# A change to a kernel

A Trainium2 kernel in Tile for eight cores. Each change is traced through the code before it is run; then its result is given, and at the end why.

## The inputs

From the reference program:

~~~python
kernel_name = 'mk_xattn_seq_d2_seqx_r8_557a71'
~~~

The reference program's inputs, by name, type and shape, before any split over the cores:

~~~text
x: bfloat16 [2, 512, 160]
ctx_2048: bfloat16 [2, 154, 256]
fside_S_0: bfloat16 [512]
L0_xattn_W_q: bfloat16 [160, 160]
L0_xattn_W_k: bfloat16 [256, 160]
L0_xattn_W_v: bfloat16 [256, 160]
L0_xattn_W_k_ip: bfloat16 [256, 160]
L0_xattn_W_v_ip: bfloat16 [256, 160]
L0_xattn_W_out: bfloat16 [160, 160]
L0_xattn_b_out: bfloat16 [160]
L1_xattn_a1_wq: bfloat16 [160, 1280]
L1_xattn_a1_wk: bfloat16 [160, 1280]
L1_xattn_a1_wv: bfloat16 [160, 1280]
L1_xattn_a1_wo: bfloat16 [1280, 160]
L1_xattn_a1_bo: bfloat16 [160]
L1_xattn_a2_wq: bfloat16 [160, 1280]
L1_xattn_a2_wk: bfloat16 [256, 1280]
L1_xattn_a2_wv: bfloat16 [256, 1280]
L1_xattn_a2_wo: bfloat16 [1280, 160]
L1_xattn_a2_bo: bfloat16 [160]
L1_xattn_ff_w1: bfloat16 [160, 1280]
L1_xattn_ff_b1: bfloat16 [1280]
L1_xattn_ff_w2: bfloat16 [640, 160]
L1_xattn_ff_b2: bfloat16 [160]
L1_xattn_ln1_g: bfloat16 [160]
L1_xattn_ln1_b: bfloat16 [160]
L1_xattn_ln2_g: bfloat16 [160]
L1_xattn_ln2_b: bfloat16 [160]
L1_xattn_ln3_g: bfloat16 [160]
L1_xattn_ln3_b: bfloat16 [160]
~~~

## The kernel

This version passes the check below. Parts that the changes do not touch are left out, as marked.

~~~python
import math
import concourse.bass as bass
from concourse import mybir
BF = mybir.dt.bfloat16
F32 = mybir.dt.float32
ACTF = mybir.ActivationFunctionType
ALU = mybir.AluOpType
AX = mybir.AxisListType
GROUPS = [list(range(8))]
# ... lines 10 to 15 stand in the diff
        "x": ("core_a", grp, None),
        "ctx_2048": ("core_a", None, None),
        "fside_S_0": (grp,),
        "L1_xattn_a1_wq": (None, grp),
# ... lines 20 to 23 left out
class Kernel:
    def __init__(self, tc, ins, outs, pool, psum):
        self.tc, self.nc, self.ins, self.out = tc, tc.nc, ins, outs[0]
        self.pool, self.psum = pool, psum
        self.run_pool = None
        self.t = {}
    def sb(self, name, shape, dtype=BF):
        t = (self.run_pool or self.pool).tile(list(shape), dtype, name=name)
        self.t[name] = t
        return t
    def big(self):
        return self.psum.tile([128, 1024], F32, name="big", tag="big", bufs=2)
    def sm(self, dtype=F32):
        n = 512 if dtype == F32 else 1024
        return self.psum.tile([128, n], dtype, name="sm", tag="sm", bufs=2)
    def pre(self):
        return self.psum.tile([128, 512], F32, name="pre", tag="pre", bufs=1)
    def after(self, inst, earlier):
        self.tc.add_manual_dep(inst.ins, earlier.ins.name,
                               mybir.DependencyInfo(mybir.DependencyClass.NoSync, mybir.DependencyReason.SCHED_ONLY),
                               reason="engine order")
    def warm(self, n, src):
        ps = self.pre()
        for _ in range(n):
            self.nc.tensor.matmul(ps[:], self.t["fill"][:, 0:128], src, start=True, stop=True)
    def acc(self):
        return self.psum.tile([128, 512], F32, name="acc", tag="acc", bufs=1)
    def acopy(self, out, in_):
        self.nc.scalar.copy(out, in_)
    def vcopy(self, out, in_):
        self.nc.vector.tensor_copy(out=out, in_=in_)
    def gcopy(self, out, in_):
        self.nc.gpsimd.tensor_copy(out=out, in_=in_)
    def rsqrt(self, out, in_, scale, half_ln, eps=None):
        kw = {} if eps is None else dict(bias=eps)
        self.nc.scalar.activation(out=out, in_=in_, func=ACTF.Ln, scale=scale, **kw)
        self.nc.scalar.activation(out=out, in_=out, func=ACTF.Exp, scale=-0.5, bias=half_ln)
    def load(self):
        nc, sb = self.nc, self.sb
        I = lambda n: self.ins[n]
        L0 = lambda n: self.ins["L0_xattn_" + n]
        L1 = lambda n: self.ins["L1_xattn_" + n]
        k80 = lambda ap: ap.rearrange("(p k) n -> p k n", p=80)
        e128 = lambda ap: ap.rearrange("(p k) n -> p k n", p=128)
        k128 = lambda ap: ap.rearrange("(k p) n -> p k n", p=128)
        def ld(eng, name, shape, src):
            t = sb(name, shape)
            eng.dma_start(out=t[:], in_=src)
        sp, act, g = nc.sync, nc.scalar, nc.gpsimd
        ld(sp, "ctx", [77, 2, 256], I("ctx_2048")[0].rearrange("(k p) e -> p k e", p=77))
        ld(act, "x", [128, 160], I("x")[0])
        ld(sp, "W_k", [128, 2, 160], e128(L0("W_k")[:, :]))
        ld(act, "W_q", [80, 2, 160], k80(L0("W_q")[:, :]))
        ld(sp, "W_v", [128, 2, 160], e128(L0("W_v")[:, :]))
        ld(act, "W_k_ip", [128, 2, 160], e128(L0("W_k_ip")[:, :]))
        nc.scalar.preload_act_table_set("natural_log_exp_and_others")
        ld(sp, "W_v_ip", [128, 2, 160], e128(L0("W_v_ip")[:, :]))
        ld(sp, "W_out", [80, 2, 160], k80(L0("W_out")[:, :]))
        for nm in ("wq", "wk"):
            t = sb("a1_" + nm, [80, 2, 384])
            sp.dma_start(out=t[:, :, 0:320], in_=k80(L1("a1_" + nm)[:, :]))
        ld(sp, "a1_wv", [80, 2, 320], k80(L1("a1_wv")[:, :]))
        ld(sp, "a2_wk", [128, 2, 1280], e128(L1("a2_wk")[:, :]))
        ld(sp, "a2_wv", [128, 2, 1280], e128(L1("a2_wv")[:, :]))
        t = sb("a1_wo", [128, 3, 160])
        sp.dma_start(out=t[:, 0:2, :], in_=k128(L1("a1_wo")[0:256, :]))
        sp.dma_start(out=t[0:64, 2, :], in_=L1("a1_wo")[256:320, :])
        ld(sp, "a2_wq", [80, 2, 1280], k80(L1("a2_wq")[:, :]))
        ld(sp, "a2_wo", [128, 10, 160], k128(L1("a2_wo")[:, :]))
        t = sb("ff_w1", [81, 2, 1280])
        sp.dma_start(out=t[0:80], in_=k80(L1("ff_w1")[:, :]))
        sp.dma_start(out=t[80:81, 1, :], in_=L1("ff_b1")[:].unsqueeze(0))
        ld(sp, "ff_w2", [128, 5, 160], L1("ff_w2")[:, :].rearrange("(p m) n -> p m n", p=128))
    def load_small(self, part):
        nc, sb, t, g = self.nc, self.sb, self.t, self.nc.gpsimd
        L1 = lambda n: self.ins["L1_xattn_" + n]
        row = lambda ap: ap[:].unsqueeze(0)
        if part == 0:
            mask = sb("mask", [128, 1])
            g.dma_start(out=mask[:], in_=self.ins["fside_S_0"][:].unsqueeze(1))
            brow = sb("brow", [1, 4, 160])
            g.dma_start(out=brow[:, 0, :], in_=row(self.ins["L0_xattn_b_out"]))
        lnp = sb(f"lnp{part}", [80, 2 + 2 * part, 2])
        names = ("ln1_g", "ln1_b") if part == 0 else ("ln2_g", "ln2_b", "ln3_g", "ln3_b")
        for k, nm in enumerate(names):
            g.dma_start(out=lnp[:, k, :], in_=L1(nm)[:].rearrange("(p k) -> p k", p=80))
        if part == 1:
            for k, nm in enumerate(("a1_bo", "a2_bo", "ff_b2")):
                g.dma_start(out=t["brow"][:, k + 1, :], in_=row(L1(nm)))
    def band(self, name, shape, width, base, pattern):
# ... lines 114 to 117 left out
        g.affine_select(out=t[:], in_=t[:], compare_op=ALU.is_ge, fill=0.0, base=base, pattern=pattern,
                        channel_multiplier=1)
        g.affine_select(out=t[:], in_=t[:], compare_op=ALU.is_ge, fill=0.0, base=width - 1 - base, pattern=neg,
                        channel_multiplier=-1)
        return t
    def consts(self):
        nc, sb, g, v = self.nc, self.sb, self.nc.gpsimd, self.nc.vector
        fill = sb("fill", [128, 512])
        v.memset(fill[:], 0.0)
        self.warm(WARM0, fill[:])
        ident = sb("ident", [128, 128])
        g.memset(ident[:], 0.0)
        g.affine_select(out=ident[:], in_=ident[:], compare_op=ALU.not_equal, fill=1.0, base=0,
                        pattern=[[-1, 128]], channel_multiplier=1)
        hm = self.band("hm", [128, 16], 8, 0, [[-8, 16]])
        jm = sb("jm", [128, 4], F32)
        v.tensor_reduce(out=jm[:], in_=hm[:].rearrange("p (g j) -> p j g", j=4), axis=AX.X, op=ALU.add)
        qm4 = sb("qm4", [128, 1], F32)
        v.tensor_reduce(out=qm4[:], in_=hm[:, 0::5], axis=AX.X, op=ALU.add)
        self.band("b32", [128, 4], 32, 0, [[-32, 4]])
        self.band("b22", [128, 4], 22, 0, [[-32, 4]])
        self.band("m80", [80, 20], 4, 0, [[-4, 20]])
        self.band("b26", [128, 4], 26, 0, [[-32, 4]])
        b26f = sb("b26f", [128, 4], F32)
        v.tensor_copy(out=b26f[:], in_=self.t["b26"][:])
        t = sb("VXA", [128, 20, 13])
        v.memset(t[:, :, 8:9], 1.0)
        zrow = sb("zrow", [1, 320])
        v.memset(zrow[:], 0.0)
        ones = sb("ones", [128, 128])
        v.memset(ones[:], 1.0)
        self.eps = sb("eps", [128, 1], F32)
        v.memset(self.eps[:], 1e-5)
        self.half_ln = sb("half_ln", [128, 1], F32)
        v.memset(self.half_ln[:], 10 * math.log(2.0))
        self.shift = sb("shift", [128, 1], F32)
        v.memset(self.shift[:], -SHIFT)
    def consts_late(self):
        sb, g = self.sb, self.nc.gpsimd
        self.b4 = self.nc.partition_id() & 4
        self.maskf = sb("maskf", [128, 1], F32)
        self.gcopy(self.maskf[:], self.t["mask"][:])
        self.lnpf = sb("lnpf", [80, 6, 2], F32)
        self.gcopy(self.lnpf[:, 0:2, :], self.t["lnp0"][:])
        t = sb("V2A", [128, 20, 65])
# ... lines 163 to 168 stand in the diff
        g.memset(t[:], 0.0)
        t = sb("nT3", [81, 2, 128])
        g.memset(t[:], 1.0)
        for nm in ("a1_wq", "a1_wk"):
            self.gcopy(self.t[nm][:, :, 320:384], self.t[nm][:, :, 256:320])
        self.load_small(1)
        self.gcopy(self.lnpf[:, 2:6, :], self.t["lnp1"][:])
    def consts_safe(self):
        sb, g = self.sb, self.nc.gpsimd
        sel = sb("sel", [128, 20, 128])
        g.memset(sel[:], 0.0)
        g.affine_select(out=sel[:], in_=sel[:], compare_op=ALU.not_equal, fill=1.0, base=0,
# ... lines 181 to 183 left out
        g.affine_select(out=selB[:, 0:4], in_=selB[:, 0:4], compare_op=ALU.not_equal, fill=1.0, base=0,
                        pattern=[[-1, 4], [-4, 4], [0, 32]], channel_multiplier=1)
        g.affine_select(out=selB[:, 4], in_=selB[:, 4], compare_op=ALU.not_equal, fill=1.0, base=-16,
# ... lines 187 to 189 left out
        g.affine_select(out=selB2[:], in_=selB2[:], compare_op=ALU.not_equal, fill=1.0, base=0,
# ... lines 191 to 193 left out
    def prep0(self):
        nc, sb, t = self.nc, self.sb, self.t
        mm = nc.tensor.matmul
        ident = t["ident"]
        ps = self.sm()
        for e in range(2):
            o = ps[:, 164 * e:164 * e + 164]
            c0 = t["ctx"][:, 0, e::2]
            c1 = t["ctx"][:, 1, e::2]
            mm(o[:, 4:81], c0, ident[0:77, 0:77], start=True, stop=True)
            mm(o[:, 81:154], c1, ident[0:77, 0:73], start=True, stop=True)
            mm(o[:, 0:4], c1, ident[0:77, 73:77], start=True, stop=True)
            mm(o[:, 154:164], c1, ident[0:77, 63:73], start=True, stop=True)
        cT = sb("ctxT", [128, 2, 164])
        self.vcopy(cT[:].rearrange("p e c -> p (e c)"), ps[:, 0:328])
        KT = sb("KT", [128, 2, 164])
        psK = self.big()
        for o, w, a, b in ((0, "W_k", 4, 164), (160, "W_k_ip", 0, 4)):
            for kc in range(2):
                mm(psK[:, o:o + b - a], t[w][:, kc, 0:128], cT[:, kc, a:b], start=kc == 0, stop=kc == 1)
        for o, w, a, b in ((164, "W_k", 4, 164), (324, "W_k_ip", 0, 4)):
            for kc in range(2):
                for j in range(4):
                    mm(psK[32 * j:32 * j + 32, o:o + b - a], t[w][:, kc, 128:160], cT[:, kc, a:b],
                       start=kc == 0, stop=kc == 1)
        self.acopy(KT[:].rearrange("p a b -> p (a b)"), psK[:, 0:328])
        psQ = self.big()
        pt = self.sm(BF)
        for k in range(2):
            nc.tensor.transpose(pt[0:80, 128 * k:128 * k + 128], t["x"][:, k::2], ident[:])
        xT = sb("xT", [80, 2, 128])
        self.vcopy(xT[:].rearrange("p a b -> p (a b)"), pt[0:80, 0:256])
        for kc in range(2):
            mm(psQ[:, 0:128], t["W_q"][:, kc, 0:128], xT[:, kc, :], start=kc == 0, stop=kc == 1)
        for kc in range(2):
            for j in range(4):
                mm(psQ[32 * j:32 * j + 32, 128:256], t["W_q"][:, kc, 128:160], xT[:, kc, :],
                   start=kc == 0, stop=kc == 1)
# ... lines 232 to 237 stand in the diff
        nc.scalar.mul(QM[:, 3, :], psQ[:, 0:128], t["jm"][:, 3:4])
        nc.scalar.mul(QM4[:], psQ[:, 128:256], t["qm4"][:])
        nc.vector.tensor_tensor(out=QX[:], in0=bq(32, 128, 4), in1=bj(32, 4), op=ALU.mult)
        for nm, c in (("KI", 0), ("KI4", 1)):
            o = sb(nm, [128, 4, 4])
            nc.gpsimd.tensor_tensor(out=o[:], in0=KT[:, c, 160:164].unsqueeze(1).broadcast_to([128, 4, 4]),
                                    in1=t["b32"][:].unsqueeze(2).broadcast_to([128, 4, 4]), op=ALU.mult)
    def persistent(self, f):
# ... lines 246 to 346 stand in the diff
        mT = self.run_pool.tile([128, 128], BF, name="mT", tag="mT", bufs=1)
        self.vcopy(mT[:], ps[:, 0:128])
        return mT
    def layer_norm_T(self, ps, k, out):
        nc, sb = self.nc, self.sb
# ... lines 352 to 358 left out
        nc.vector.tensor_scalar(out=xh[:], in0=ps, scalar1=mv[:, 0:1], scalar2=rs[:], op0=ALU.subtract, op1=ALU.mult)
        pt = [self.sm(BF), self.sm(BF)]
        for kc in range(2):
            self.gate = nc.tensor.transpose(pt[kc][0:80, 0:128], xh[:, kc::2], self.t["ident"][:])
        g = lambda kc: self.lnpf[:, 2 * k, kc:kc + 1]
        b = lambda kc: self.lnpf[:, 2 * k + 1, kc:kc + 1]
        nc.vector.tensor_scalar(out=out[0:80, 0, :], in0=pt[0][0:80, 0:128], scalar1=g(0), scalar2=b(0),
                                op0=ALU.mult, op1=ALU.add)
        nc.scalar.activation(out=out[0:80, 1, :], in_=pt[1][0:80, 0:128], func=ACTF.Identity, bias=b(1), scale=g(1))
    def split_residual(self, ps, k):
        hi = self.sb(f"hi{k}", [128, 160])
        lo = self.sb(f"lo{k}", [128, 160])
        self.acopy(hi[:], ps)
        self.nc.vector.tensor_tensor(out=lo[:], in0=ps, in1=hi[:], op=ALU.subtract)
        return hi, lo
    def open_residual(self, res, bias):
        mm = self.nc.tensor.matmul
        o = self.acc()[:, 0:160]
        for n, r in enumerate(res):
            mm(o, self.t["ident"][:], r[:], start=n == 0, stop=False)
        mm(o, self.t["ones"][0:1, :], self.t["brow"][:, bias, :], start=False, stop=False)
        return o
    def head_sums(self, o, n, A, B, B4, ra, rb, rb4):
        mm = self.nc.tensor.matmul
# ... lines 383 to 390 left out
    def layer0(self, safe):
        nc, sb, t = self.nc, self.sb, self.t
        mm = nc.tensor.matmul
        scale = 8 ** -0.5
        flat = lambda a: a.rearrange("p a b -> p (a b)")
        def kt(h, a, b):
            if h < 16:
                return t["KT"][32 * (h // 4):32 * (h // 4) + 32, 0, a:b]
            return t["KT"][32 * (h - 16):32 * (h - 16) + 32, 1, a:b]
        def qm(h):
            r = slice(32 * (h // 4), 32 * (h // 4) + 32)
            return t["QM"][r, h % 4, :] if h < 16 else t["QM4"][32 * (h - 16):32 * (h - 16) + 32, :]
        if safe:
            for j in range(5):
                hs = range(j, 16, 4) if j < 4 else range(16, 20)
                qb = (self.big(), self.big())
                for g, h in enumerate(hs):
# ... lines 408 to 416 left out
        ekw = dict(func=ACTF.Exp, scale=scale)
        def scores_a(o, g):
            r = slice(32 * g, 32 * g + 32) if g < 4 else slice(0, 32)
            mm(o, t["KT"][r, g // 4, 0:128], flat(t["QM"][r] if g < 4 else t["QX"][:]), start=True, stop=not safe)
            if safe:
                for j in range(4):
                    mm(o[:, 128 * j:128 * j + 128], t["sel"][:, 4 * g + j, :], mT[:], start=False, stop=j == 3)
        def scores_b(o, hs, sel):
            for g, h in enumerate(hs):
                mm(o[32 * g:32 * g + 32, :], kt(h, 128, 160), qm(h), start=True, stop=not safe)
            if safe:
                mm(o, t["selB"][:, sel].rearrange("p a b -> p (a b)"), mT[:], start=False, stop=True)
        SA = [self.big(), self.big()]
# ... lines 430 to 435 stand in the diff
        nc.scalar.activation(out=flat(EB[:]), in_=SB[:, 0:512], **ekw)
        nc.scalar.activation(out=flat(EA[:, 8:16, :]), in_=SA[1][:], **ekw)
        S4 = self.sm()
        scores_a(S4[:], 4)
# ... lines 440 to 449 stand in the diff
        WB = sb("WB", [128, 4, 128])
        WB4 = sb("WB4", [128, 128])
        q22 = lambda g: slice(32 * g, 32 * g + 22)
        for gp in range(2):
            ps = self.big()
            ea = flat(EA[:, 8 * gp:8 * gp + 8, :])
            for k in range(2):
                g = 2 * gp + k
                o = ps[:, 512 * k:512 * k + 512]
                mm(o, GA[:, 0:128], ea[:, 512 * k:512 * k + 512], start=True, stop=False)
                mm(o, GB[q22(g), 0:128], flat(EB[q22(g), :, :]), start=False, stop=True)
            nc.vector.tensor_tensor(out=flat(WA[:, 8 * gp:8 * gp + 8, :]), in0=ps[:], in1=ea, op=ALU.mult)
        psR = self.sm()
        self.head_sums(psR, 13, EA, EB, EB4, t["VXA"], t["VXB"], t["VX4"])
        R = sb("R", [128, 20, 13], F32)
# ... lines 465 to 470 stand in the diff
        mm(S4B[:, 192:208], t["QM4"][:], flat(t["KI4"][:]), start=True, stop=True)
        ipsc = sb("ipsc", [128, 80], F32)
        nc.scalar.mul(ipsc[:], S4B[:, 128:208], 2 * scale)
        ps = self.sm()
        ea = flat(EA[:, 16:20, :])
        mm(ps[:], GA[:, 0:128], ea, start=True, stop=False)
        for j in range(4):
            mm(ps[:, 128 * j:128 * j + 128], t["GX"][:, j, :], EB4[:], start=False, stop=j == 3)
        nc.vector.tensor_tensor(out=flat(WA[:, 16:20, :]), in0=ps[:], in1=ea, op=ALU.mult)
        ps = self.sm()
        for g in range(4):
            mm(ps[32 * g:32 * g + 32, :], GA[:, 128:160], flat(EA[:, 4 * g:4 * g + 4, :]), start=True, stop=False)
        for g in range(4):
            mm(ps[32 * g:32 * g + 32, :], GB[q22(g), 128:160], flat(EB[q22(g), :, :]), start=False, stop=True)
        nc.vector.tensor_tensor(out=flat(WB[:]), in0=ps[:], in1=flat(EB[:]), op=ALU.mult)
        ps = self.sm()
        for j in range(4):
            mm(ps[32 * j:32 * j + 32, 0:128], GA[:, 128:160], EA[:, 16 + j, :], start=True, stop=False)
# ... lines 489 to 513 stand in the diff
        self.rsqrt(rn[:], ss[:], 1.0, 0.0)
        b4 = lambda a: a[:].unsqueeze(2).broadcast_to([128, 20, 4])
        v4 = lambda a: a[:].rearrange("p (h n) -> p h n", n=4)
        sem = sb("sem", [128, 80], F32)
        nc.vector.tensor_tensor(out=v4(sem), in0=R[:, :, 9:13], in1=b4(rn), op=ALU.mult)
        fu = sb("fu", [128, 80], F32)
        nc.vector.tensor_tensor(out=fu[:], in0=ipsc[:], in1=sem[:], op=ALU.add)
        if safe:
            m4 = sb("m4", [128, 20], F32)
            nc.vector.tensor_reduce(out=m4[:], in_=v4(fu), axis=AX.X, op=ALU.max)
            nc.vector.tensor_tensor(out=v4(fu), in0=v4(fu), in1=b4(m4), op=ALU.subtract)
# ... lines 525 to 529 left out
        nc.vector.reciprocal(out=r4[:], in_=s4)
        pp = sb("pp", [128, 80])
        nc.vector.scalar_tensor_tensor(out=v4(pp), in0=v4(e4), scalar=self.maskf[:], in1=b4(r4),
                                       op0=ALU.mult, op1=ALU.mult)
        pt = self.sm(BF)
        nc.tensor.transpose(pt[0:80, 0:128], pp[:], t["ident"][:])
        pT = sb("pT", [80, 128])
        self.vcopy(pT[:], pt[0:80, 0:128])
        mm(x1, pT[:], t["VW"][:], start=False, stop=True)
        return x1
    def attn1(self, safe, x1):
        nc, sb, t, tc = self.nc, self.sb, self.t, self.tc
# ... lines 542 to 555 stand in the diff
        V1 = t["V1"]
        def project(p):
            for dst, w, cp in ((KT, "a1_wk", self.vcopy), (QT, "a1_wq", self.acopy if p == 0 else self.vcopy)):
                ps = self.sm()
                for kc in range(2):
# ... lines 561 to 573 stand in the diff
            for p in range(3):
                for rt in range(4):
                    for j in range(2 if p < 2 else 1):
                        ps = self.sm()
                        r = slice(64 * j, 64 * j + 64)
                        mm(ps[:], QT[r, p, 128 * rt:128 * rt + 128], KT[r, p, :], start=True, stop=True)
                        nc.vector.tensor_reduce(out=t["mrow"][:, 4 * (2 * p + j) + rt:4 * (2 * p + j) + rt + 1],
                                                in_=ps[:], axis=AX.X, op=ALU.max, negate=True)
            mT = self.max_to_rows()
        def sub_max(o, h, r0=0, n=4):
            if safe:
                for rt in range(n):
                    mm(o[:, 128 * rt:128 * rt + 128], t["sel"][:, 4 * h + r0 + rt, :], mT[:], start=False, stop=rt == n - 1)
        E1 = sb("E1", [128, 2, 4, 2, 512])
        E4 = sb("E4", [128, 2, 2, 2, 256])
# ... lines 589 to 603 stand in the diff
                r = slice(64 * (c % 2), 64 * (c % 2) + 64)
                o = ps[:, 512 * (c % 2) + 256 * (c // 2):512 * (c % 2) + 256 * (c // 2) + 256]
                mm(o, KT[r, 2, 128 * c:128 * c + 128], QT[r, 2, 256 * rh:256 * rh + 256], start=True, stop=not safe)
                sub_max(o, 4, 2 * rh, 2)
            nc.scalar.activation(out=E4[:, rh].rearrange("p a b r -> p (a b r)"), in_=ps[:], **ekw)
        def pv(h, e, r0, n):
            ps = self.sm()
            for rt in range(n):
                for c in range(4):
                    mm(ps[:, 65 * rt:65 * rt + 65], e(c, r0 + rt), V1[:, c, h, :], start=c == 0, stop=c == 3)
            o = ps[:, 0:65 * n].rearrange("p (r d) -> p r d", d=65)
            rc = self.recs[:, 20 + 4 * h + r0:20 + 4 * h + r0 + n]
            nc.vector.reciprocal(out=rc, in_=o[:, :, 64])
            nc.vector.tensor_tensor(out=O1[:, r0:r0 + n, h, :], in0=o[:, :, 0:64],
                                    in1=rc.unsqueeze(2).broadcast_to([128, n, 64]), op=ALU.mult)
        def flip(p, r0, n, cp):
            w = 128 if p < 2 else 64
            pt = self.sm(BF)
            for rt in range(n):
                nc.tensor.transpose(pt[0:w, 128 * rt:128 * rt + 128],
                                    O1[:, r0 + rt, 2 * p:2 * p + w // 64, :].rearrange("p h d -> p (h d)"), t["ident"][:])
            cp(O1T[0:w, p, 128 * r0:128 * r0 + 128 * n], pt[0:w, 0:128 * n])
        def out_proj(ps, q, p):
            w = 128 if p < 2 else 64
            for k in range(2):
# ... lines 629 to 653 stand in the diff
        for q in range(2):
            mm(W[q][:, 0:320], t["zrow"][:, 0:128], t["zrow"][:], start=True, stop=False)
            for p in range(2):
                out_proj(W[q], q, p)
        for q in range(2):
            pv(4, lambda c, rt: E4[:, q, c % 2, c // 2, 128 * (rt - 2 * q):128 * (rt - 2 * q) + 128], 2 * q, 2)
            flip(2, 2 * q, 2, self.vcopy if q else self.acopy)
# ... lines 661 to 673 stand in the diff
        return x2
    def attn2(self, safe, x2):
        nc, sb, t = self.nc, self.sb, self.t
        mm = nc.tensor.matmul
        nT = sb("nT2", [80, 2, 128])
        self.layer_norm_T(x2, 1, nT)
        res = self.split_residual(x2, 1)
        QT = sb("QT2", [128, 10, 128])
        KT, V2A, V2B = t["KT2"], t["V2A"], t["V2B"]
        for q in range(3):
            pr = range(4 * q, min(10, 4 * q + 4))
            ps = self.sm()
            for n, p in enumerate(pr):
# ... lines 687 to 689 left out
            (self.acopy if q % 2 else self.vcopy)(
                QT[:, 4 * q:4 * q + len(pr), :].rearrange("p a b -> p (a b)"), ps[:, 0:128 * len(pr)])
        if safe:
            for p in range(10):
                ps = self.big()
                for j in range(2):
                    r = slice(64 * j, 64 * j + 64)
                    mm(ps[:, 512 * j:512 * j + 154], QT[r, p, :], KT[r, p, 0:154], start=True, stop=True)
# ... lines 698 to 703 left out
        ekw = dict(func=ACTF.Exp, scale=0.125, **({} if safe else dict(bias=self.shift[:])))
        for k, (p0, n) in enumerate(((0, 4), (4, 4), (8, 2))):
            ps = self.big()
            for p in range(p0, p0 + n):
                for j in range(2):
                    r = slice(64 * j, 64 * j + 64)
                    o = ps[:, 512 * j + 128 * (p - p0):512 * j + 128 * (p - p0) + 128]
                    mm(o, KT[r, p, 0:128], QT[r, p, :], start=True, stop=not safe)
                    if safe:
                        mm(o, t["sel"][:, 2 * p + j, :], mT[:], start=False, stop=True)
            nc.scalar.activation(out=EA[:, :, p0:p0 + n, :].rearrange("p j i r -> p j (i r)"),
                                 in_=ps[:].rearrange("p (a b) -> p a b", a=2)[:, :, 0:128 * n], **ekw)
            b0, nb = p0 // 2, n // 2
            ps = self.sm()
            for i in range(b0, b0 + nb):
                o = ps[:, 128 * (i - b0):128 * (i - b0) + 128]
                for k in range(4):
                    r = slice(64 * (k % 2), 64 * (k % 2) + 64)
                    mm(o[32 * k:32 * k + 32, :], KT[r, 2 * i + k // 2, 128:160], QT[r, 2 * i + k // 2, :],
                       start=True, stop=not safe)
                if safe:
                    mm(o, t["selB2"][:, i].rearrange("p a b -> p (a b)"), mT[:], start=False, stop=True)
            nc.scalar.activation(out=EB[:, b0:b0 + nb, :].rearrange("p i r -> p (i r)"), in_=ps[:, 0:128 * nb], **ekw)
        O2 = sb("O2", [128, 20, 64])
        O2T = sb("O2T", [128, 10, 128])
        x3 = self.open_residual(res, 2)
        for i in range(5):
            ps = self.sm()
            mm(ps[:, 0:260], EB[:, i, :], V2B[:, i].rearrange("p a b -> p (a b)"), start=True, stop=False)
            for k in range(4):
                h = 4 * i + k
                mm(ps[:, 65 * k:65 * k + 65], EA[:, h % 2, h // 2, :], V2A[:, h, :], start=False, stop=k == 3)
            pv = ps[:, 0:260].rearrange("p (r d) -> p r d", d=65)
            rc = self.recs[:, 40 + 4 * i:44 + 4 * i]
            nc.vector.reciprocal(out=rc, in_=pv[:, :, 64])
            nc.vector.tensor_tensor(out=O2[:, 4 * i:4 * i + 4, :], in0=pv[:, :, 0:64],
                                    in1=rc.unsqueeze(2).broadcast_to([128, 4, 64]), op=ALU.mult)
            pt = self.sm(BF)
# ... lines 742 to 749 left out
    def ffn(self, x3):
        nc, sb, t, tc = self.nc, self.sb, self.t, self.tc
        mm = nc.tensor.matmul
        nT = t["nT3"]
        self.layer_norm_T(x3, 2, nT)
        res = self.split_residual(x3, 2)
        h = []
        for part in (1, 0):
            ps = self.big()
# ... lines 759 to 766 left out
        for c in (slice(0, 384), slice(384, 640)):
            nc.scalar.activation(out=gl[:, c], in_=h[0][:, c], func=ACTF.Gelu)
            nc.vector.tensor_tensor(out=act[:, c], in0=h[1][:, c], in1=gl[:, c], op=ALU.mult)
        x4 = self.open_residual(res, 3)
# ... lines 771 to 773 left out
        self.vcopy(ob[:], x4)
        allo = sb("allo", [128, 1280])
        with tc.collective(replica_groups=GROUPS, shared_outs=[allo[:]], sems=1) as cc:
            (recv,) = cc.sems
            inc = cc.remote_dma_broadcast_einops(allo[:], ob[:], remote_sem=recv,
                                                 repeat="R (a b) f -> S (R a) (b f)", sizes=dict(b=8))
            cc.wait_inc(recv, inc, acquire=[allo[:]])
        nc.sync.dma_start(out=self.out[:, :, :].flatten().rearrange("(p f) -> p f", p=128), in_=allo[:])
    def check(self):
        nc, sb, t, tc = self.nc, self.sb, self.t, self.tc
# ... lines 784 to 788 left out
        ps = self.sm()
        nc.tensor.matmul(ps[:, 0:80], t["ones"][:], good[:], start=True, stop=True)
# ... lines 791 to 793 left out
        nc.vector.tensor_scalar(out=bad[:], in0=low[:].broadcast_to([128, 2]), scalar1=127.5, scalar2=None,
                                op0=ALU.is_lt)
        bads = sb("bads", [128, 8, 2])
        with tc.collective(replica_groups=GROUPS, shared_outs=[bads[:]], sems=1) as cc:
            (recv,) = cc.sems
            inc = cc.remote_dma_broadcast_einops(bads[:], bad[:], remote_sem=recv, repeat="R p f -> S p R f")
# ... lines 800 to 802 left out
    def run(self, safe):
        x1 = self.layer0(safe)
        x2 = self.attn1(safe, x1)
        x3 = self.attn2(safe, x2)
        if not safe:
            self.check()
        self.ffn(x3)
def kernel(tc, ins, outs):
    nc = tc.nc
# ... lines 812 to 823 stand in the diff
                k.consts_safe()
                k.run(True)
~~~

## The check

Each version is built for the chip and then run in the instruction-level simulator with its race detector on. The run must end, and the outputs must be finite and agree with the reference within bounds. A version can fail by a data race, a semaphore race, a deadlock, NaN or inf, wrong values, a read of memory that it has not written, or a refusal by the build. The simulator fills memory that was never written with NaN and refuses most reads of bytes that still belong to an earlier tile. Tile gives a tile its slot at its first write; tiles of one tag take their slots in the order in which the code first writes them, while other ready work may be reordered; a deadlock over slots is found when the kernel is built.

## Change 1, to the kernel above

~~~diff
--- before.py
+++ after.py
@@ -10,6 +10,7 @@
 SHIFT = 30.0
 DEN_LIMIT = 1e28
 WARM0 = 6
+IDLE_A2A = 6
 def input_shard_spec():
     grp = ("core_b", "hbm")
     return {
@@ -163,6 +164,7 @@
         g.memset(t[:, :, 64:65], 1.0)
         t = sb("V2B", [128, 5, 4, 65])
         self.gcopy(t[:, :, :, 64:65], self.t["b26"][:].unsqueeze(1).unsqueeze(3).broadcast_to([128, 5, 4, 1]))
+        sb("KT2", [128, 10, 160])
         t = sb("V1", [128, 4, 5, 65])
         g.memset(t[:, :, :, 64:65], 1.0)
         t = sb("a2a_in", [128, 8, 160])
@@ -232,6 +234,7 @@
         QM = sb("QM", [128, 4, 128])
         QM4 = sb("QM4", [128, 128])
         QX = sb("QX", [32, 4, 128])
+        self.gram()
         bq = lambda P, c, n: psQ[0:P, c:c + 128].unsqueeze(1).broadcast_to([P, n, 128])
         bj = lambda P, n: t["jm"][0:P, 0:n].unsqueeze(2).broadcast_to([P, n, 128])
         nc.vector.tensor_tensor(out=QM[:, 0:3, :], in0=bq(128, 0, 3), in1=bj(128, 3), op=ALU.mult)
@@ -246,101 +249,124 @@
         run_pool, self.run_pool = self.run_pool, None
         f()
         self.run_pool = run_pool
-    def prep0b(self):
+    def gram(self):
+        nc, sb, t = self.nc, self.sb, self.t
+        mm = nc.tensor.matmul
+        cT = t["ctxT"]
+        self.psG = ps = self.pre()
+        for kc in range(2):
+            mm(ps[:, 0:164], cT[:, kc, 4:132], cT[:, kc, :], start=kc == 0, stop=kc == 1)
+        for kc in range(2):
+            for j in range(4):
+                mm(ps[32 * j:32 * j + 32, 164:328], cT[:, kc, 132:164], cT[:, kc, :], start=kc == 0, stop=kc == 1)
+        sq = sb("sq", [128, 2, 4])
+        nc.vector.tensor_tensor(out=sq[:], in0=cT[:, :, 0:4], in1=cT[:, :, 0:4], op=ALU.mult)
+        for kc in range(2):
+            mm(ps[:, 328:332], t["ones"][:], sq[:, kc, :], start=kc == 0, stop=kc == 1)
+    def gram_evac(self):
+        nc, sb, t, ps = self.nc, self.sb, self.t, self.psG
+        G = sb("G", [128, 2, 164])
+        self.vcopy(G[:].rearrange("p a b -> p (a b)"), ps[:, 0:328])
+        t["GA"], t["GB"] = G[:, 0, 4:164], G[:, 1, 4:164]
+        inv = sb("inv", [128, 4], F32)
+        nc.vector.tensor_scalar(out=inv[:], in0=ps[:, 328:332], scalar1=1e-24, scalar2=None, op0=ALU.max)
+        GX = sb("GX", [128, 4, 128])
+        nc.gpsimd.tensor_tensor(out=GX[:], in0=G[:, 1, 4:132].unsqueeze(1).broadcast_to([128, 4, 128]),
+                                in1=t["b22"][:].unsqueeze(2).broadcast_to([128, 4, 128]), op=ALU.mult)
+    def values0(self):
         nc, sb, t = self.nc, self.sb, self.t
         mm = nc.tensor.matmul
         cT = t["ctxT"]
         ps = self.pre()
         for kc in range(2):
-            mm(ps[:, 0:164], cT[:, kc, 4:132], cT[:, kc, :], start=kc == 0, stop=kc == 1)
+            mm(ps[:, 0:160], cT[:, kc, 4:132], t["W_v"][:, kc, :], start=kc == 0, stop=kc == 1)
         for kc in range(2):
             for j in range(4):
-                mm(ps[32 * j:32 * j + 32, 164:328], cT[:, kc, 132:164], cT[:, kc, :], start=kc == 0, stop=kc == 1)
-        sq = sb("sq", [128, 2, 4])
-        nc.vector.tensor_tensor(out=sq[:], in0=cT[:, :, 0:4], in1=cT[:, :, 0:4], op=ALU.mult)
-        for kc in range(2):
-            mm(ps[:, 328:332], t["ones"][:], sq[:, kc, :], start=kc == 0, stop=kc == 1)
-        GA = sb("GA", [128, 160])
-        self.acopy(GA[:], ps[:, 4:164])
-        GB = sb("GB", [128, 160])
-        self.acopy(GB[:], ps[:, 168:328])
-        GX = sb("GX", [128, 4, 128])
-        nc.gpsimd.tensor_tensor(out=GX[:], in0=GB[:, 0:128].unsqueeze(1).broadcast_to([128, 4, 128]),
-                                in1=t["b22"][:].unsqueeze(2).broadcast_to([128, 4, 128]), op=ALU.mult)
-        inv = sb("inv", [128, 4], F32)
-        nc.vector.tensor_scalar(out=inv[:], in0=ps[:, 328:332], scalar1=1e-24, scalar2=None, op0=ALU.max)
+                mm(ps[32 * j:32 * j + 32, 160:320], cT[:, kc, 132:164], t["W_v"][:, kc, :], start=kc == 0, stop=kc == 1)
+        for k in range(2):
+            for kc in range(2):
+                mm(ps[0:80, 320 + 4 * k:324 + 4 * k], t["W_v_ip"][:, kc, k::2], cT[:, kc, 0:4],
+                   start=kc == 0, stop=kc == 1)
+        return ps
+    def values0_evac(self, ps):
+        nc, sb, t, g = self.nc, self.sb, self.t, self.nc.gpsimd
+        inv, G = t["inv"], t["G"]
         self.rsqrt(inv[:], inv[:], 2.0 ** 20, self.half_ln[:])
         VXA = t["VXA"]
+        vb = sb("vb", [128, 168])
+        self.acopy(VXA[:, :, 0:8], ps[:, 0:160].rearrange("p (h d) -> p h d", d=8))
+        self.acopy(vb[:, 0:160], ps[:, 160:320])
+        self.acopy(vb[0:80, 160:168], ps[0:80, 320:328])
         VXB = sb("VXB", [128, 4, 4, 13])
         VX4 = sb("VX4", [128, 4, 13])
+        tipB = sb("tipB", [128, 4])
+        nc.vector.tensor_tensor(out=tipB[:], in0=G[:, 1, 0:4], in1=inv[:], op=ALU.mult)
+        nc.vector.tensor_tensor(out=VXA[:, :, 9:13], in0=G[:, 0, 0:4].unsqueeze(1).broadcast_to([128, 20, 4]),
+                                in1=inv[:].unsqueeze(1).broadcast_to([128, 20, 4]), op=ALU.mult)
         b22 = t["b22"]
-        nc.vector.tensor_tensor(out=VXA[:, :, 9:13], in0=ps[:, 0:4].unsqueeze(1).broadcast_to([128, 20, 4]),
-                                in1=inv[:].unsqueeze(1).broadcast_to([128, 20, 4]), op=ALU.mult)
-        tipB = sb("tipB", [128, 4])
-        nc.vector.tensor_tensor(out=tipB[:], in0=ps[:, 164:168], in1=inv[:], op=ALU.mult)
         bm = lambda n: b22[:].unsqueeze(2).unsqueeze(3).broadcast_to([128, 4, 4, n])
         b4 = lambda n: b22[:].unsqueeze(2).broadcast_to([128, 4, n])
+        v = vb[:, 0:160].rearrange("p (g j d) -> p g j d", j=4, d=8)
         self.gcopy(VXB[:, :, :, 8:9], bm(1))
         self.gcopy(VX4[:, :, 8:9], b4(1))
-        tb = tipB[:].unsqueeze(1).broadcast_to([128, 4, 4])
-        nc.gpsimd.tensor_tensor(out=VX4[:, :, 9:13], in0=tb, in1=b4(4), op=ALU.mult)
+        g.tensor_tensor(out=VX4[:, :, 0:8], in0=v[:, 4], in1=b4(8), op=ALU.mult)
+        g.tensor_tensor(out=VXB[:, :, :, 0:8], in0=v[:, 0:4], in1=bm(8), op=ALU.mult)
+        g.tensor_tensor(out=VX4[:, :, 9:13], in0=tipB[:].unsqueeze(1).broadcast_to([128, 4, 4]), in1=b4(4), op=ALU.mult)
         for j in range(4):
             self.gcopy(VXB[:, :, j, 9:13], VX4[:, :, 9:13])
+        vd = sb("vd", [80, 2, 20, 4])
+        for k in range(2):
+            g.tensor_tensor(out=vd[:, k], in0=vb[0:80, 160 + 4 * k:164 + 4 * k].unsqueeze(1).broadcast_to([80, 20, 4]),
+                            in1=t["m80"][:].unsqueeze(2).broadcast_to([80, 20, 4]), op=ALU.mult)
+    def ip_out(self):
+        nc, sb, t = self.nc, self.sb, self.t
         ps = self.pre()
-        for kc in range(2):
-            mm(ps[:, 0:160], cT[:, kc, 4:132], t["W_v"][:, kc, :], start=kc == 0, stop=kc == 1)
-        for kc in range(2):
-            for j in range(4):
-                mm(ps[32 * j:32 * j + 32, 160:320], cT[:, kc, 132:164], t["W_v"][:, kc, :], start=kc == 0, stop=kc == 1)
-        self.acopy(VXA[:, :, 0:8], ps[:, 0:160].rearrange("p (h d) -> p h d", d=8))
-        v = ps[:, 160:320].rearrange("p (g j d) -> p g j d", j=4, d=8)
-        nc.vector.tensor_tensor(out=VXB[:, :, :, 0:8], in0=v[:, 0:4], in1=bm(8), op=ALU.mult)
-        nc.vector.tensor_tensor(out=VX4[:, :, 0:8], in0=v[:, 4], in1=b4(8), op=ALU.mult)
-    def prep0c(self):
-        nc, sb, t = self.nc, self.sb, self.t
+        for k in range(2):
+            nc.tensor.matmul(ps[0:80, 0:160], t["vd"][:, k].rearrange("p h n -> p (h n)"), t["W_out"][:, k, :],
+                             start=k == 0, stop=k == 1)
+        VW = sb("VW", [80, 160])
+        self.acopy(VW[:], ps[0:80, 0:160])
+    def prep2(self):
+        nc, t = self.nc, self.t
         mm = nc.tensor.matmul
         cT = t["ctxT"]
-        ps = self.pre()
-        for k in range(2):
-            for kc in range(2):
-                mm(ps[0:80, 4 * k:4 * k + 4], t["W_v_ip"][:, kc, k::2], cT[:, kc, 0:4], start=kc == 0, stop=kc == 1)
-        vd = sb("vd", [80, 2, 20, 4])
-        for k in range(2):
-            nc.vector.tensor_tensor(out=vd[:, k], in0=ps[0:80, 4 * k:4 * k + 4].unsqueeze(1).broadcast_to([80, 20, 4]),
-                                    in1=t["m80"][:].unsqueeze(2).broadcast_to([80, 20, 4]), op=ALU.mult)
-        for k in range(2):
-            mm(ps[0:80, 8:168], vd[:, k].rearrange("p h n -> p (h n)"), t["W_out"][:, k, :], start=k == 0, stop=k == 1)
-        VW = sb("VW", [80, 160])
-        self.acopy(VW[:], ps[0:80, 8:168])
-    def prep2(self, gate):
-        nc, sb, t = self.nc, self.sb, self.t
-        mm = nc.tensor.matmul
-        cT = t["ctxT"]
-        KT2 = sb("KT2", [128, 10, 160])
+        KT2 = t["KT2"]
         for q in range(4):
             ps = self.pre()
-            ps_p = range(3 * q, min(10, 3 * q + 3))
-            for n, p in enumerate(ps_p):
+            pr = range(3 * q, min(10, 3 * q + 3))
+            for n, p in enumerate(pr):
                 for kc in range(2):
-                    m = mm(ps[:, 160 * n:160 * n + 160], t["a2_wk"][:, kc, 128 * p:128 * p + 128], cT[:, kc, 0:160],
-                           start=kc == 0, stop=kc == 1)
-                    if p == 0:
-                        self.after(m, gate)
-            self.vcopy(KT2[:, 3 * q:3 * q + len(ps_p), :].rearrange("p a b -> p (a b)"), ps[:, 0:160 * len(ps_p)])
+                    mm(ps[:, 160 * n:160 * n + 160], t["a2_wk"][:, kc, 128 * p:128 * p + 128], cT[:, kc, 0:160],
+                       start=kc == 0, stop=kc == 1)
+            yield
+            self.bg_copy(KT2[:, 3 * q:3 * q + len(pr), :].rearrange("p a b -> p (a b)"), ps[:, 0:160 * len(pr)])
+            yield
         for c0, n in ((0, 512), (512, 512), (1024, 256)):
             ps = self.pre()
             for kc in range(2):
                 mm(ps[:, 0:n], cT[:, kc, 0:128], t["a2_wv"][:, kc, c0:c0 + n], start=kc == 0, stop=kc == 1)
-            self.vcopy(t["V2A"][:, c0 // 64:(c0 + n) // 64, 0:64], ps[:, 0:n].rearrange("p (h d) -> p h d", d=64))
+            yield
+            self.bg_copy(t["V2A"][:, c0 // 64:(c0 + n) // 64, 0:64], ps[:, 0:n].rearrange("p (h d) -> p h d", d=64))
+            yield
             ps = self.pre()
             for kc in range(2):
                 for j in range(4):
                     mm(ps[32 * j:32 * j + 32, 0:n], cT[:, kc, 128:160], t["a2_wv"][:, kc, c0:c0 + n],
                        start=kc == 0, stop=kc == 1)
+            yield
             i0, ni = c0 // 256, n // 256
             nc.vector.tensor_tensor(out=t["V2B"][:, i0:i0 + ni, :, 0:64],
                                     in0=ps[:, 0:n].rearrange("p (i k d) -> p i k d", k=4, d=64),
                                     in1=t["b26"][:].unsqueeze(1).unsqueeze(3).broadcast_to([128, ni, 4, 64]), op=ALU.mult)
+            yield
+    def bg(self, n, copy=None):
+        if self.fast:
+            self.bg_copy = copy or self.vcopy
+            for _ in range(n):
+                next(self.background, None)
+    def idle(self, n, src=None):
+        if self.fast:
+            self.warm(n, self.t["fill"][:] if src is None else src)
     def max_to_rows(self):
         ps = self.sm(BF)
         self.nc.tensor.transpose(ps[:, 0:128], self.t["mrow"][:], self.t["ident"][:])
@@ -430,6 +456,8 @@
         for g in range(4):
             scores_a(SA[g // 2][:, 512 * (g % 2):512 * (g % 2) + 512], g)
         nc.scalar.activation(out=flat(EA[:, 0:8, :]), in_=SA[0][:], **ekw)
+        if not safe:
+            self.persistent(self.gram_evac)
         SB = self.sm()
         for j in range(4):
             scores_b(SB[:, 128 * j:128 * j + 128], range(j, 16, 4), j)
@@ -440,10 +468,11 @@
         nc.scalar.activation(out=flat(EA[:, 16:20, :]), in_=S4[:], **ekw)
         S4B = self.acc()
         scores_b(S4B[:, 0:128], range(16, 20), 4)
+        if not safe:
+            psV = self.values0()
         nc.scalar.activation(out=EB4[:], in_=S4B[:, 0:128], **ekw)
         if not safe:
-            self.persistent(self.prep0b)
-            self.persistent(self.prep0c)
+            self.persistent(lambda: self.values0_evac(psV))
             self.persistent(self.consts_late)
         GA, GB = t["GA"], t["GB"]
         WA = sb("WA", [128, 20, 128])
@@ -465,6 +494,11 @@
         self.acopy(R[:].rearrange("p h d -> p (h d)"), psR[:, 0:260])
         den2 = self.recs[:, 0:20]
         nc.gpsimd.tensor_tensor(out=den2, in0=R[:, :, 8], in1=R[:, :, 8], op=ALU.mult)
+        rec = sb("rec", [128, 20], F32)
+        nc.vector.reciprocal(out=rec[:], in_=R[:, :, 8])
+        text = sb("text", [128, 160])
+        nc.gpsimd.tensor_tensor(out=text[:].rearrange("p (h d) -> p h d", d=8), in0=R[:, :, 0:8],
+                                in1=rec[:].unsqueeze(2).broadcast_to([128, 20, 8]), op=ALU.mult)
         for j in range(4):
             mm(S4B[:, 128:192].rearrange("p (g j n) -> p g j n", j=4, n=4)[:, :, j, :], t["QM"][:, j, :], t["KI"][:],
                start=True, stop=True)
@@ -489,25 +523,23 @@
         for j in range(4):
             mm(ps[32 * j:32 * j + 32, 0:128], GB[q22(j), 128:160], EB4[q22(j), :], start=False, stop=True)
         nc.vector.tensor_tensor(out=WB4[:], in0=ps[:, 0:128], in1=EB4[:], op=ALU.mult)
+        x1 = self.acc()[:, 0:160]
+        mm(x1, t["ident"][:], t["x"][:], start=True, stop=False)
+        mm(x1, t["ones"][0:1, :], t["brow"][:, 0, :], start=False, stop=False)
+        if not safe:
+            self.persistent(self.ip_out)
+        pt = self.sm(BF)
+        for kc in range(2):
+            nc.tensor.transpose(pt[0:80, 128 * kc:128 * kc + 128], text[:, kc::2], t["ident"][:])
+        tT = sb("tT", [80, 2, 128])
+        self.acopy(tT[:].rearrange("p a b -> p (a b)"), pt[0:80, 0:256])
+        for kc in range(2):
+            mm(x1, tT[:, kc, :], t["W_out"][:, kc, :], start=False, stop=False)
+        self.bg(2, self.acopy)
         ones = t["ones"][:, 0:20].unsqueeze(2)
         b22 = t["b22"][:].unsqueeze(2)
         psN = self.sm()
         self.head_sums(psN, 1, WA, WB, WB4, ones, b22.unsqueeze(2).broadcast_to([128, 4, 4, 1]), b22)
-        rec = sb("rec", [128, 20], F32)
-        nc.vector.reciprocal(out=rec[:], in_=R[:, :, 8])
-        text = sb("text", [128, 160])
-        nc.gpsimd.tensor_tensor(out=text[:].rearrange("p (h d) -> p h d", d=8), in0=R[:, :, 0:8],
-                                in1=rec[:].unsqueeze(2).broadcast_to([128, 20, 8]), op=ALU.mult)
-        x1 = self.acc()[:, 0:160]
-        mm(x1, t["ident"][:], t["x"][:], start=True, stop=False)
-        mm(x1, t["ones"][0:1, :], t["brow"][:, 0, :], start=False, stop=False)
-        pt = self.sm(BF)
-        for kc in range(2):
-            nc.tensor.transpose(pt[0:80, 128 * kc:128 * kc + 128], text[:, kc::2], t["ident"][:])
-        tT = sb("tT", [80, 2, 128])
-        self.acopy(tT[:].rearrange("p a b -> p (a b)"), pt[0:80, 0:256])
-        for kc in range(2):
-            mm(x1, tT[:, kc, :], t["W_out"][:, kc, :], start=False, stop=False)
         ss = sb("ss", [128, 20], F32)
         nc.vector.scalar_tensor_tensor(out=ss[:], in0=den2, scalar=1e-24, in1=psN[:, 0:20], op0=ALU.mult, op1=ALU.max)
         rn = sb("rn", [128, 20], F32)
@@ -542,14 +574,14 @@
         mm = nc.tensor.matmul
         nT = sb("nT1", [80, 2, 128])
         self.layer_norm_T(x1, 0, nT)
-        gate = self.gate
         every = sb("every", [80, 8, 256])
         with tc.collective(replica_groups=GROUPS, shared_outs=[every[:]], sems=1) as cc:
             (recv,) = cc.sems
             inc = cc.remote_dma_broadcast_einops(every[:], nT[:].rearrange("p a b -> p (a b)"), remote_sem=recv,
                                                  repeat="R p f -> S p R f")
+            res = self.split_residual(x1, 0)
+            self.bg(6)
             cc.wait_inc(recv, inc, acquire=[every[:]])
-        res = self.split_residual(x1, 0)
         ev = every[:, bass.ds(self.b4, 4), :]
         KT = sb("KT1", [128, 3, 512])
         QT = sb("QT1", [128, 3, 512])
@@ -561,13 +593,12 @@
                     mm(ps[:].rearrange("p (s r) -> p s r", s=4), t[w][:, kc, 128 * p:128 * p + 128],
                        ev[:, :, 128 * kc:128 * kc + 128], start=kc == 0, stop=kc == 1)
                 cp(dst[:, p, :], ps[:])
-        def values():
-            for c in range(4):
-                ps = self.sm()
-                e1 = every[:, bass.ds(self.b4 + c, 1), :].rearrange("p a f -> p (a f)")
-                for kc in range(2):
-                    mm(ps[:, 0:320], e1[:, 128 * kc:128 * kc + 128], t["a1_wv"][:, kc, :], start=kc == 0, stop=kc == 1)
-                self.vcopy(V1[:, c, :, 0:64], ps[:, 0:320].rearrange("p (h d) -> p h d", d=64))
+        def values(c):
+            ps = self.sm()
+            e1 = every[:, bass.ds(self.b4 + c, 1), :].rearrange("p a f -> p (a f)")
+            for kc in range(2):
+                mm(ps[:, 0:320], e1[:, 128 * kc:128 * kc + 128], t["a1_wv"][:, kc, :], start=kc == 0, stop=kc == 1)
+            self.vcopy(V1[:, c, :, 0:64], ps[:, 0:320].rearrange("p (h d) -> p h d", d=64))
         if safe:
             for p in range(3):
                 project(p)
@@ -589,15 +620,14 @@
         O1 = sb("O1", [128, 4, 5, 64])
         O1T = sb("O1T", [128, 3, 512])
         ekw = dict(func=ACTF.Exp, scale=0.125, **({} if safe else dict(bias=self.shift[:])))
-        def scores(p):
-            for c in range(4):
-                ps = self.big()
-                for j in range(2):
-                    r = slice(64 * j, 64 * j + 64)
-                    mm(ps[:, 512 * j:512 * j + 512], KT[r, p, 128 * c:128 * c + 128], QT[r, p, :],
-                       start=True, stop=not safe)
-                    sub_max(ps[:, 512 * j:512 * j + 512], 2 * p + j)
-                nc.scalar.activation(out=E1[:, p, c].rearrange("p j r -> p (j r)"), in_=ps[:], **ekw)
+        def scores(p, c):
+            ps = self.big()
+            for j in range(2):
+                r = slice(64 * j, 64 * j + 64)
+                mm(ps[:, 512 * j:512 * j + 512], KT[r, p, 128 * c:128 * c + 128], QT[r, p, :],
+                   start=True, stop=not safe)
+                sub_max(ps[:, 512 * j:512 * j + 512], 2 * p + j)
+            nc.scalar.activation(out=E1[:, p, c].rearrange("p j r -> p (j r)"), in_=ps[:], **ekw)
         def scores_last(rh):
             ps = self.big()
             for c in range(4):
@@ -629,25 +659,36 @@
                 rt = 2 * q + k
                 mm(ps[:, 160 * k:160 * k + 160], O1T[0:w, p, 128 * rt:128 * rt + 128], t["a1_wo"][0:w, p, :],
                    start=False, stop=k == 1 and p == 2)
+        pv0 = lambda p, j: pv(2 * p + j, lambda c, rt: E1[:, p, c, j, 128 * rt:128 * rt + 128], 0, 4)
         if not safe:
             project(0)
-        scores(0)
+        scores(0, 0)
+        scores(0, 1)
         if not safe:
             project(1)
-        values()
+        scores(0, 2)
+        values(0)
+        values(1)
+        scores(0, 3)
+        values(2)
+        values(3)
+        scores(1, 0)
+        pv0(0, 0)
+        scores(1, 1)
+        pv0(0, 1)
+        scores(1, 2)
         if not safe:
             project(2)
-        scores(1)
-        for j in range(2):
-            pv(j, lambda c, rt: E1[:, 0, c, j, 128 * rt:128 * rt + 128], 0, 4)
         flip(0, 0, 4, self.vcopy)
+        scores(1, 3)
+        self.bg(4)
         scores_last(0)
+        self.bg(2)
+        pv0(1, 0)
         scores_last(1)
-        for j in range(2):
-            pv(2 + j, lambda c, rt: E1[:, 1, c, j, 128 * rt:128 * rt + 128], 0, 4)
+        pv0(1, 1)
+        self.bg(2)
         flip(1, 0, 4, self.vcopy)
-        if not safe:
-            self.persistent(lambda: self.prep2(gate))
         a2a_in = t["a2a_in"]
         Wt = self.big()
         W = [Wt[:, 512 * q:512 * q + 512] for q in range(2)]
@@ -661,13 +702,15 @@
             out_proj(W[q], q, 2)
             (self.vcopy if q == 0 else self.acopy)(a2a_in[:, bass.ds(self.b4 + 2 * q, 2), :],
                                                    W[q][:, 0:320].rearrange("p (k f) -> p k f", k=2))
+        self.bg(100)
         a2a_out = sb("a2a_out", [128, 8, 160])
         with tc.collective(replica_groups=GROUPS, shared_outs=[a2a_out[:]], sems=1) as cc:
             (recv,) = cc.sems
             inc = cc.remote_dma_broadcast_einops(a2a_out[:], a2a_in[:], remote_sem=recv,
                                                  rearrange="R p S f -> S p R f")
+            x2 = self.open_residual(res, 1)
+            self.idle(IDLE_A2A)
             cc.wait_inc(recv, inc, acquire=[a2a_out[:]])
-        x2 = self.open_residual(res, 1)
         for s in range(4):
             mm(x2, t["ident"][:], a2a_out[:, bass.ds(self.b4 + s, 1), :].rearrange("p a f -> p (a f)"),
                start=False, stop=s == 3)
@@ -812,12 +855,16 @@
     with tc.sbuf_pool(name="sbuf", bufs=1) as pool, tc.psum_pool(name="ps", bufs=1) as psum:
         k = Kernel(tc, ins, outs, pool, psum)
         k.recs = pool.tile([128, 80], F32, name="recs")
-        k.consts()
-        k.load()
-        k.prep0()
-        k.load_small(0)
-        with tc.sbuf_pool(name="fast", bufs=1) as k.run_pool:
+        k.fast = True
+        with tc.sbuf_pool(name="fast", bufs=1) as run_pool, tc.manual_schedule():
+            k.load()
+            k.consts()
+            k.load_small(0)
+            k.prep0()
+            k.background = k.prep2()
+            k.run_pool = run_pool
             k.run(False)
+            k.fast = False
             flag = nc.values_load(k.flag[0:1, 0:1], min_val=0, max_val=1)
         with tc.If(flag > 0):
             with tc.sbuf_pool(name="safe", bufs=1) as k.run_pool:
~~~

### Trace

1. The diff, hunk by hunk.
   - A constant `IDLE_A2A = 6` is added.
   - `consts_late` creates the tile `KT2` [128,10,160] without writing it.
   - `prep0` calls `gram()`: tag `pre`, columns 0:332.
   - `prep0b/0c/prep2(gate)` become `gram`, `gram_evac`, `values0`, `values0_evac`, `ip_out`, a generator `prep2`, and `bg` and `idle`. New tiles are G [128,2,164] (for GA, GB) and vb [128,168].
   - `layer0` places these calls; `rec`/`text` and the opening of `x1` (tag `acc`) move earlier.
   - `attn1` drops `gate`, moves `split_residual` and `bg(6)` before `wait_inc`, splits `values` and `scores` per chunk, interleaves `pv0`, and opens `x2` plus `idle(6)` before the second wait.
   - `kernel` loads first, opens `fast` earlier, and puts the fast path under `tc.manual_schedule()`.

2. PSUM total. `big` takes 2 × 4 KiB = 4 banks, `sm` 2, `pre` 1, `acc` 1: eight banks, as before. No tag or buf count changes.

3. With instructions kept in written order, a slot deadlock needs a tile whose last use stands at or after the next tile's first write in the same slot. `pre` has one slot, so is its chain closed?
   - `warm` writes first, with no reader. `gram` writes psG.
   - psG is read by `self.vcopy(G...)` and by the `inv` tensor_scalar, both in `gram_evac`, which stands after `SA[0]`'s exp.
   - `values0` writes the next tile only after `scores_b(S4B...)`, thus later. Its readers are three `acopy` in `values0_evac`, which precede `ip_out`.
   - `ip_out`'s tile is read by the VW `acopy` before `bg(2, self.acopy)`.
   Every hand-over up to there runs forward.

4. The generator holds its `pre` tile across a yield. Could another `pre` writer fall between? Four KT2 rounds give 2 steps each (8), three value chunks give 4 each (12): 20 steps. Calls take 2, 6, 4, 2, 2, then 100. The boundaries 2, 8, 12, 14, 16 are all even, so each call ends after an evacuation; `bg(100)` takes the last 4 and `next(..., None)` absorbs the rest. `idle` calls `pre()` only afterwards. `bg_copy` is set in `bg` before `next`, so the name exists when the generator uses it. Closed.

5. `acc`, one slot. S4B's last reader is `nc.scalar.mul(ipsc[:], S4B[:, 128:208], ...)`, before the moved `x1` opening. x1's last readers are the layer norm and `split_residual(x1, 0)`, which now stands before `open_residual(res, 1)`. x2 is thus written after hi/lo have read x1, and `res` is bound before its use. The accumulation of x1 stays open while `ip_out` and `bg` issue `start=True`, but those land in the `pre` bank; PSUM clearing covers only the bank written, as the Trainium skill's PSUM page states. The same holds for x2 during `idle`.

6. Groups inside `gram`. Columns 0:164 finish both kc before 164:328 opens; there, j=0..3 at kc=0 open four quadrants, each closed at kc=1. Clearing is per bank and quadrant, so none clears another's open sum. 328:332 comes last. In `values0` the 80-partition outputs 320:324 and 324:328 run one after another, after the others stopped. Does a late clear disturb finished values? Only bits are cleared, not data.

7. Names and first writers.
   - `ones`, `b22`, `m80`, `jm` are written in `consts`, now before `prep0`.
   - `x`, `W_v`, `W_out`, `a2_wk` come from `load`.
   - `brow` row 0 comes from `load_small(0)`.
   - G is written whole: 328 columns from ps 0:328, of which gram wrote 0:164 and 164:328.
   - GA = G[:,0,4:164] corresponds to the old ps 4:164; GB = G[:,1,4:164] to the old 168:328.
   - `vb[0:80,160:168]` is written from 320:328; vd reads only `vb[0:80, 160..168]`.
   - `KT2` exists once `consts_late` has run, before the first `bg`, and its 10 planes are filled by trips of 3,3,3,1. attn2 reads them after `bg(100)`.

8. Shapes and engines. v is [128,5,4,8]; `v[:, 4]` [128,4,8] matches VX4 0:8 and `b4(8)`. `v[:, 0:4]` matches `bm(8)`. vd's slice is [80,20,4] against m80 [80,20] broadcast. GpSimd operands here, among them G, vb, tipB, b22, m80 and VX4, are all SBUF; the PSUM reads went to ScalarE and VectorE, which GpSimd's lack of a PSUM port requires. Does GpSimd cross cores between `VX4[:, :, 9:13]` and its copies? The partitions are the same, and Tile tracks the tiles.

9. `attn1` order.
   - project(0) precedes scores(0,0); project(1) precedes scores(1,0); project(2) precedes scores_last(0).
   - pv0(0,0) needs E1[:,0,0..3] and V1[:,0..3]: scores(0,3) and values(3) are written before it.
   - pv0(1,0) stands after scores(1,3). flip(0) follows pv0(0,1); flip(1) follows pv0(1,1). `pv(4)` follows both scores_last.
   - On the safe path all projects run first and skip here.
   `big` rotates through scores and then `Wt`, each score tile read by its exp before the slot's next writer.

10. Collectives. Between send and `wait_inc` there are matmuls, copies and hi/lo work, none touching `every` or `a2a_out`. nT1 is only read. x2's sum reads `a2a_out` after the wait. Whether the block admits other instructions is not printed as forbidden; nothing shown refuses it.

11. Dropped `gate`: `self.after(m, gate)` was a NoSync ordering hint, so no wait carrying data goes with it. Space: G is 656 B against 640 B, vb adds 336 B; growth is small.

12. Safe path: `fast=False` stops `bg` and `idle`. GA, GB, VXA, VW and KT2 live in the outer pool, because `persistent` clears `run_pool` and `consts` runs before `run_pool` is set. They survive the `fast` pool.

13. Weighing: no fault was found. The riskiest new access is psG held in the single `pre` slot across the scores; `self.persistent(self.gram_evac)` standing before `psV = self.values0()` closes it. Work inside the collective blocks under the manual schedule remains the uncertainty. The forecast is a pass.

Verdict before the run: it passes the check (chance of passing: 80 in 100).

### Result

The version passed the check.

## Why change 1 passed

A near version read memory that it had not written, or went out of bounds:

~~~text
concourse.bass_interp.WorkerFailure: Worker process crashed during simulation: 1 (exit code 1), 2 (exit code 1), 3 (exit code 1), 4 (exit code 1), 5 (exit code 1), 6 (exit code 1), 7 (exit code 1), 8 (exit code 1)
Worker 1 raised RuntimeError: Attempt to read data for psum tensor pre_323 (id: 12) accessed memory that's potentially conflicting with
- pre_257 (line 41, id: 6)
(The other worke
~~~

From that version to this one:

~~~diff
--- before.py
+++ after.py
@@ -296,5 +296,6 @@
         vb = sb("vb", [128, 168])
         self.acopy(VXA[:, :, 0:8], ps[:, 0:160].rearrange("p (h d) -> p h d", d=8))
-        self.acopy(vb[:], ps[:, 160:328])
+        self.acopy(vb[:, 0:160], ps[:, 160:320])
+        self.acopy(vb[0:80, 160:168], ps[0:80, 320:328])
         VXB = sb("VXB", [128, 4, 4, 13])
         VX4 = sb("VX4", [128, 4, 13])
~~~

The weakest spot is the evacuation of `values0`'s `pre` tile. Most of that tile is written on 128 partitions: columns 0:160 in one piece, 160:320 in four 32-partition pieces. The image-prompt values are the exception: `mm(ps[0:80, 320 + 4 * k:324 + 4 * k], ...)` fills columns 320:328 on 80 partitions only. Partitions 80 to 127 of those columns are never written by this tile. `pre` has one slot, so they still hold an earlier `pre` tile; `gram` wrote 164:328 and 328:332 on all 128 partitions.

The near version copied `ps[:, 160:328]` in one go, 128 partitions wide. The message says that a read of `pre_323` touched memory potentially conflicting with `pre_257`. It names only the tag, but the repair changes only the copy out of the `values0` tile, so `pre_323` is that tile; `gram`'s psG was the last `pre` tile before it to write those bytes, so `pre_257` is psG. The rule, from the check, is that most reads of bytes still belonging to an earlier tile are refused, and this copy's was.

The passing version splits the copy: `ps[:, 160:320]` into `vb[:, 0:160]`, and `ps[0:80, 320:328]` into `vb[0:80, 160:168]`. The only later reader of those columns, `vd`, takes `vb[0:80, ...]`, so the unwritten corner of `vb` is not read either. On a chip the near version's extra values would have reached no consumer; not run.

The trace in hindsight. The forecast was right. The decision rested on step 3's single-slot `pre` chain and step 4's even generator boundaries: 8 + 12 = 20 yields, stops at 2, 8, 12, 14 and 16. Both recount correctly.

Step 7 came nearest the real risk, matching the write of `vb[0:80,160:168]` to `vd`'s reads. It did not ask whether the PSUM columns 320:328 exist on all 128 partitions, and step 13 named psG's slot as the riskiest access instead.

The doubt of steps 10 and 13 about work inside the collective blocks under `tc.manual_schedule()` is settled for build and simulator only. Some shapes rest on left-out lines, among them those of `head_sums`.

To carry over. When a PSUM tile in a one-slot tag is filled by matmuls of different partition counts, check that each evacuating copy covers only partitions and columns which that tile's own matmuls wrote, and that later readers keep to the same rectangle.
